# A change to a kernel

A Trainium2 kernel in raw Bass. Each change is traced through the code before it is run; then its result is given, and at the end why.

## The inputs

From the reference program:

~~~python
kernel_name = 'mk_conv_preact_d2_conv_nchw128_r4_5c31e9'
~~~

The reference program's inputs, by name, type and shape:

~~~text
x: float32 [4, 32, 64, 64]
L0_conv_conv_a_w: float32 [16, 32, 3, 3]
L0_conv_conv_a_b: float32 [16]
L0_conv_conv_b_w: float32 [16, 32, 3, 3]
L0_conv_conv_b_b: float32 [16]
L0_conv_bn_a_gamma: float32 [16]
L0_conv_bn_a_beta: float32 [16]
L0_conv_bn_a_mean: float32 [16]
L0_conv_bn_a_var: float32 [16]
L0_conv_bn_b_gamma: float32 [16]
L0_conv_bn_b_beta: float32 [16]
L0_conv_bn_b_mean: float32 [16]
L0_conv_bn_b_var: float32 [16]
L0_conv_att_a_w: float32 [1, 18, 1, 1]
L0_conv_att_a_b: float32 [1]
L0_conv_att_b_w: float32 [1, 18, 1, 1]
L0_conv_att_b_b: float32 [1]
L0_conv_att_bn_a_gamma: float32 [1]
L0_conv_att_bn_a_beta: float32 [1]
L0_conv_att_bn_a_mean: float32 [1]
L0_conv_att_bn_a_var: float32 [1]
L0_conv_att_bn_b_gamma: float32 [1]
L0_conv_att_bn_b_beta: float32 [1]
L0_conv_att_bn_b_mean: float32 [1]
L0_conv_att_bn_b_var: float32 [1]
L0_conv_attn_a_w: float32 [1, 4, 3, 3]
L0_conv_attn_b_w: float32 [1, 4, 3, 3]
L0_conv_scale1: float32 []
L0_conv_scale2: float32 []
L1_conv_offset_w: float32 [18, 32, 3, 3]
L1_conv_offset_b: float32 [18]
L1_conv_mod_w: float32 [9, 32, 3, 3]
L1_conv_mod_b: float32 [9]
L1_conv_weight: float32 [32, 32, 3, 3]
L1_conv_bias: float32 [32]
L1_conv_gamma: float32 [32]
L1_conv_beta: float32 [32]
~~~

## The kernel

This version passes the check below. Parts that the changes do not touch are left out, as marked.

~~~python
import concourse.bass as bass
from concourse import mybir
from contextlib import ExitStack
import numpy as np
B, C, H, W = 4, 32, 64, 64
NPIX = H * W
KK = 9
BR = C // 2
P128 = B * C
PAD_T = 2
XR, XC = H + 6, W + 2
AR = H + 2
CH_ROWS = 8
NCH = H // CH_ROWS
HH = H // 2
NQ = HH // CH_ROWS
NT = B * HH
NOFF = 27
NCOL = B * NOFF
ATT_ROWS = KK * B * 2
POS_ROWS = KK * 4
MAP_ROWS = ATT_ROWS + POS_ROWS
IMLEN = H * AR
NPART = 3
NXP = NPART * B
SELK = NXP * 2 + 2
KW = KK * C
G3 = 3 * C
GW = KK * G3
ZPIECE = 10
ZLEAD = 6
ZSLOTS = HH + ZLEAD
MAP_PARTS = ((0, 4, 5), (4, 6, 7), (6, 8, 8))
BR_EPS, ATT_EPS, GN_EPS, BN_EPS = 1e-3, 1e-5, 1e-5, 1e-5
BANK = 512
CREDIT = 4
V_CB, V_GAMMA, V_BETA, V_MEAN, V_VAR, V_ATTW, V_SCALE, V_DBIAS, V_DGAMMA, V_DBETA = range(10)
A_WGH, A_WGW, A_B, A_GAMMA, A_BETA, A_MEAN, A_VAR = range(7)
def conv_deform_kernel(nc, d, scratch, out):
    f32 = mybir.dt.float32
    bf16 = mybir.dt.bfloat16
    ALU = mybir.AluOpType
    ACT = mybir.ActivationFunctionType
    AX = mybir.AxisListType
    ds = bass.ds
    ctx = ExitStack()
    with ctx:
        def sb(name, shape, dt=f32):
            return ctx.enter_context(nc.sbuf_tensor(name, shape, dt))
        def sem(name):
            return ctx.enter_context(nc.semaphore(name))
# ... lines 52 to 60 left out
        offb = sb("offb", [P128, NCOL])
        rbias = sb("rbias", [P128, 3])
        warm = sb("warm", [P128, 6])
        avg4 = sb("avg4", [P128, P128])
# ... lines 65 to 71 left out
        wzp = sb("wzp", [P128, 2, KW], bf16)
        dist = sb("dist", [P128, 2, KK * W])
        hx = sb("hx", [P128, 2, KK, 2 * W])
        prod = sb("prod", [P128, 2, GW])
        reach = sb("reach", [P128, HH * B])
        reach_c = sb("reach_c", [P128, 2])
        reach_i = sb("reach_i", [1, NT], mybir.dt.int32)
        far_code = sb("far_code", [1, 2, 2 * NT])
        tile_code = sb("tile_code", [1, NT])
        next_far = sb("next_far", [1, NT + 1], mybir.dt.int32)
        far_r = sb("far_r", [P128, 1])
        far_w = sb("far_w", [P128, KK])
        far_u = sb("far_u", [P128, KK])
        far_s = sb("far_s", [P128, C])
        zreg = sb("zreg", [P128, ZSLOTS, KW])
        preg = sb("preg", [P128, KK * HH * W], bf16)
        areg = sb("areg", [P128, NPIX])
# ... lines 89 to 100 left out
        z_sb = zreg
# ... lines 102 to 120 left out
        ps = ctx.enter_context(nc.psum_tensor("ps", [P128, 8 * BANK], f32))
# ... lines 122 to 156 left out
        hx_zeroed = sem("hx_zeroed")
        hx_ready = sem("hx_ready")
        off_ready = sem("off_ready")
        off_saved = sem("off_saved")
# ... lines 161 to 164 left out
        mod_ready = sem("mod_ready")
        hya_ready = sem("hya_ready")
        hy_ready = sem("hy_ready")
        quarter_link = sem("quarter_link")
        split = sem("split")
        wz_loaded = sem("wz_loaded")
        wzp_ready = sem("wzp_ready")
        xparts_ready = sem("xparts_ready")
        xparts_stored = sem("xparts_stored")
        xs_loaded = sem("xs_loaded")
        zrow_made = sem("zrow_made")
        zrow_saved = sem("zrow_saved")
        dist_made = sem("dist_made")
        dist_ready = sem("dist_ready")
        g_ready = sem("g_ready")
        g_used = sem("g_used")
        acc_ready = sem("acc_ready")
        acc_final = sem("acc_final")
        outt_made = sem("outt_made")
        outt_saved = sem("outt_saved")
        bst_ready = sem("bst_ready")
        bmean_ready = sem("bmean_ready")
        bvar_in = sem("bvar_in")
        bvar_ready = sem("bvar_ready")
        bnc_ready = sem("bnc_ready")
# ... lines 190 to 206 left out
        def per_tile(ap):
            return ap.rearrange("p (y b k) -> p y b k", y=HH, b=B)
        dist_ps = ps[:, 0:KK * W]
        TAPS = (range(0, BANK // G3), range(BANK // G3, KK))
        def g_ps(u, h):
            at = (2 + 2 * u + h) * BANK
            return ps[:, at:at + len(TAPS[h]) * G3].rearrange("p (k r o) -> p k r o", r=3, o=C)
        tp_ps = ps[0:NPART * B * KK, 4 * BANK:5 * BANK].bitcast(bf16)
        far_ps = ps[:, 2 * BANK:2 * BANK + KW]
        def z_ps(u):
            return ps[:, (6 + u) * BANK:(6 + u) * BANK + KW]
        def pair(row):
            return xpad[:, ds(row, 2, step=HH), :]
        def col(i, n=P128):
            return small[0:n, i:i + 1]
        MV, RSTD, BS, BB, MV2, RSTD2, MVB, SQ, MEANB, DB, VARB, SC, SH, T0, T1 = \
            0, 2, 3, 4, 5, 7, 8, 10, 11, 12, 13, 14, 15, 16, 17
        ROOT_IN, ROOT_OUT, ROOT_TMP = 40, 44, 48
        PX_DMAS = 2 * KK
        NLATE = 2 * B + 5
        LOADS = [(q * CH_ROWS + (ZLEAD if q else 0), (q + 1) * CH_ROWS + ZLEAD) for q in range(NQ)]
        PIECES = [(q * ZPIECE, min((q + 1) * ZPIECE, ZSLOTS)) for q in range(NQ)]
        NORM1 = NCH // 2
        block = ctx.enter_context(nc.Block())
        FAR = H + 2
        FAR1 = 128
        def far_rows(eng, tile, turn):
            tiles, turns, code = (eng.alloc_register(n) for n in ("far_tiles", "far_turn", "far_code"))
            eng.reg_mov(tiles, 0)
            eng.reg_mov(turns, 0)
            eng.reg_load(code, next_far[0:1, 0:1])
            with eng.While(lambda: eng.snap(code, min_val=0, max_val=NT * FAR1) < NT * FAR1):
                now = eng.snap(code, min_val=0, max_val=NT * FAR1 - 1)
                t = eng.snap(now // FAR1, min_val=0, max_val=NT - 1)
                reach_t = eng.snap(now % FAR1, min_val=1, max_val=FAR)
                y, b = eng.snap(t // B, min_val=0, max_val=HH - 1), eng.snap(t % B, min_val=0, max_val=B - 1)
                tile(b, y, eng.snap(tiles, min_val=0, max_val=NT))
                eng.reg_add(tiles, tiles, 1)
                with eng.Fori(1, reach_t + 1) as e:
                    n = eng.snap(turns, min_val=0, max_val=2 * NT * FAR)
                    for i, sign in enumerate((1, -1)):
                        turn(b, y, e + 1, sign, n + i)
                    eng.reg_add(turns, turns, 2)
                eng.reg_load(code, next_far[0:1, ds(t + 1, 1)])
        @block.sync
        def _(sync):
# ... lines 253 to 272 left out
            sync.dma_start(sel[:, :, :], d["sel"].bitcast(bf16)).then_inc(late_loaded, 16)
            for i, (c0, c1, saved) in enumerate(MAP_PARTS):
                sync.wait_ge(att_saved, saved + CREDIT)
                n0, n1 = c0 * CH_ROWS * AR, min(c1 * CH_ROWS * AR, IMLEN - 2)
                for t in range(KK):
                    o = (t // 3) * AR + t % 3
# ... lines 279 to 281 left out
            sync.dma_start(px[SELK - 2:SELK, :, :], d["prow"].bitcast(bf16)).then_inc(px_ready, 16)
            def store_parts(q):
                sync.wait_ge(xparts_ready, 2 * (q + 1))
                for b in range(B):
                    sync.dma_start(scratch.rearrange("(b q c) f -> b c q f", b=B, q=NPART)
                                   [b, :, :, PIECES[q][0] * P128:PIECES[q][1] * P128],
                                   xparts[b * C:(b + 1) * C, :, PIECES[q][0] * P128:PIECES[q][1] * P128])\
                        .then_inc(xparts_stored, 16)
            def load_piece(b, q):
                f0, f1 = LOADS[q][0] * P128, LOADS[q][1] * P128
                rows = scratch.rearrange("(b r) f -> b r f", b=B)[ds(b, 1), :, f0:f1]\
                    .rearrange("b r f -> (b r) f")
                sync.dma_start(xs_sb[0:NPART * C, f0:f1], rows).then_inc(xs_loaded, 16)
                sync.dma_start(xs_sb[NPART * C:P128, f0:f1], rows[0:C, :]).then_inc(xs_loaded, 16)
            def regroup_offsets(q):
                n = CH_ROWS * W
                sync.wait_ge(px_ready, 16 * (1 + q * PX_DMAS))
                sync.wait_ge(tp_saved, q + 1 + CREDIT)
                for g in range(2):
                    for k in range(KK):
                        sync.dma_start(px[g * NXP:(g + 1) * NXP, k, q * n:(q + 1) * n],
                                       tpart[k * NXP:(k + 1) * NXP,
                                             g * HH * W + q * n:g * HH * W + (q + 1) * n])\
                            .then_inc(px_ready, 16)
            for q in range(NQ - 1):
                regroup_offsets(q)
                store_parts(q)
            sync.wait_ge(off_ready, HH + CREDIT)
            sync.wait_ge(xparts_stored, 16 * B * (NQ - 1))
            load_piece(0, 0)
            store_parts(NQ - 1)
            regroup_offsets(NQ - 1)
            for q in range(1, NQ):
                sync.wait_ge(xs_loaded, 32 * q)
                if q == NQ - 1:
                    sync.wait_ge(xparts_stored, 16 * B * NQ)
                load_piece(0, q)
            with sync.Fori(1, B) as b:
                for q in range(NQ):
                    sync.wait_ge(zrow_made, b * ZSLOTS + (LOADS[q][1] - ZSLOTS + CREDIT))
                    sync.sem_inc(load_turns, 1)
                    sync.wait_ge(xs_loaded, b * (32 * NQ) + 32 * q)
                    sync.sem_inc(load_turns, 1)
                    load_piece(b, q)
            for c in range(NCH):
                sync.wait_ge(res_ready, c + 1)
                sync.dma_start(out[:, c * BANK:(c + 1) * BANK], x_sb[:, c * BANK:(c + 1) * BANK])\
                    .then_inc(stored, 16)
            sync.wait_ge(stored, 16 * NCH)
        @block.gpsimd
        def _(pool):
            pool.memset(w0[:, :, :], 0.0).then_inc(w0_zeroed, 1)
# ... lines 334 to 336 left out
            pool.memset(attpad, 0.0).then_inc(attpad_zeroed, 1)
            pool.memset(hx[:, :, :, :], 0.0).then_inc(hx_zeroed, 1)
            def stage_row(slot, row):
                for dx in range(3):
                    pool.tensor_copy(stage[:, slot, dx, :].rearrange("p (g x) -> p g x", g=2),
                                     pair(row)[:, :, dx:dx + W]).then_inc(row_staged, 1)
            pool.wait_ge(norm2, 2)
# ... lines 344 to 346 left out
            pool.wait_ge(norm2, 4)
            with pool.Fori(1, HH // 4) as iy:
                y = iy * 4
                for u in range(4):
                    pool.wait_ge(off_ready, y + (u - 1 + CREDIT))
                    pool.sem_inc(pool_turns, 1)
                    stage_row((u + 1) % 4, y + (u + 1 + PAD_T))
            far_row = pool.alloc_register("far_row")
            def far_stage(b, y, row, sign, n):
                pool.wait_ge(far_zmade, n + CREDIT)
                pool.sem_inc(pool_turns, 1)
                for ky in range(3):
                    for g in range(2):
                        at = y + (g * HH + ky - 1 + PAD_T) + (row if sign > 0 else row * -1)
                        pool.reg_alu(far_row, at + FAR, FAR + PAD_T - 1, ALU.max)
                        pool.reg_alu(far_row, far_row, FAR + PAD_T + H, ALU.min)
                        pool.reg_alu(far_row, far_row, FAR, ALU.subtract)
                        r = pool.snap(far_row, min_val=PAD_T - 1, max_val=PAD_T + H)
                        pool.tensor_copy(far_x[:, ky, g * W:(g + 1) * W],
                                         xpad[:, ds(r, 1), 1:1 + W].rearrange("p a x -> p (a x)"))\
                            .then_inc(far_staged, 1)
            pool.wait_ge(reach_ready, 2)
            pool.wait_ge(px_ready, 16 * (1 + NQ * PX_DMAS))
            far_rows(pool, lambda b, y, n: None, far_stage)
        @block.tensor
        def _(pe):
            pe.wait_ge(norm1, 1)
            pe.wait_ge(w0_loaded, 16 * B)
            def conv_chunk(c, u):
                for t in range(KK):
                    rows = xpad[:, ds(c * CH_ROWS + (PAD_T - 1 + t // 3), CH_ROWS), t % 3:t % 3 + W]
                    mm = pe.matmul(ps[:, u * BANK:(u + 1) * BANK], w0[:, t, :], rows,
                                   start=t == 0, stop=t == KK - 1)
                mm.then_inc(conv_ready, 1)
            def att_chunk(c, u):
                pe.wait_ge(f_ready, c + (1 + CREDIT))
                pe.wait_ge(att_saved, c + (CREDIT - 1))
                pe.matmul(ps[0:B * 2, (2 + u) * BANK:(3 + u) * BANK], attw[:, :],
                          f_sb[:, ds(c * BANK, BANK)], start=True, stop=True).then_inc(att_ready, 1)
            def map_chunk(c, u):
                pe.wait_ge(sig_ready, c + (CREDIT - 1))
                rows = im2col[:, ds(c * (CH_ROWS * AR), CH_ROWS * AR)]\
                    .rearrange("p (r x) -> p r x", x=AR)[:, :, 0:W]
                pe.matmul(ps[:, (4 + u) * BANK:(5 + u) * BANK], mapw[:, :], rows,
                          start=True, stop=True).then_inc(map_ready, 1)
# ... lines 392 to 416 left out
            def conv_quarter(q):
                for u in range(CH_ROWS):
                    rows = q * (3 * CH_ROWS) + u * 3
                    if not (isinstance(rows, int) and rows == 0):
                        pe.wait_ge(row_staged, rows)
                    pe.wait_ge(off_saved, q * CH_ROWS + (u - 4 + CREDIT + 1))
                    for t in range(KK):
                        mm = pe.matmul(ps[:, (u % 4) * BANK:(u % 4) * BANK + NCOL],
                                       stage[:, (u + t // 3 - 1) % 4, t % 3, :],
                                       woff[:, t, :], start=t == 0, stop=t == KK - 1)
                    mm.then_inc(off_ready, 1)
            def parts_quarter(q):
                pe.wait_ge(parts_ready, q + 1)
                pe.wait_ge(tp_saved, q + CREDIT)
                for i in range(CH_ROWS):
                    mm = pe.transpose(tp_ps[:, i * P128:(i + 1) * P128],
                                      parts[:, ds(q * CH_ROWS + i, 1), :, :, :]
                                      .rearrange("p y k q b -> p (y k q b)"), identh[:, :])
                mm.then_inc(tp_ready, 1)
            pe.wait_ge(first_staged, 9)
            conv_quarter(0)
            with pe.Fori(1, NQ) as q:
                conv_quarter(q)
                parts_quarter(q - 1)
            pe.wait_ge(reach_in, NQ)
            pe.transpose(ps[:, 6 * BANK:6 * BANK + P128], reach[:, :], identf[:, :]).then_inc(reach_t, 1)
            parts_quarter(NQ - 1)
            pe.wait_ge(reach_col, 1)
            pe.matmul(ps[0:1, 7 * BANK:7 * BANK + P128], reach_c[:, 1:2], identf[:, :],
                      start=True, stop=True).then_inc(reach_row, 1)
            pe.wait_ge(reach_read, 1)
            def distance(b, y):
                w = sel[:, ds(b, 1), :].rearrange("p a n -> p (a n)")
                first = BANK // W
                for k0, k1 in ((first, KK), (0, first)):
                    mm = pe.matmul(dist_ps[:, k0 * W:k1 * W], w, px[:, k0:k1, ds(y * W, W)],
                                   start=True, stop=True)
                mm.then_inc(dist_made, 1)
            def z_row(b, n, u):
                pe.wait_ge(zrow_saved, b * ZSLOTS + n + (CREDIT - 1))
                for i in range(2):
                    mm = pe.matmul(z_ps(u), xs_sb[:, ds(n * P128, P128)], wzp[:, i, :],
                                   start=i == 0, stop=i == 1)
                mm.then_inc(zrow_made, 1)
            pe.wait_ge(wzp_ready, 4)
            pe.wait_ge(px_ready, 16 * (1 + PX_DMAS))
            distance(0, 0)
            pe.wait_ge(dist_ready, 1)
            distance(0, 1)
            with pe.Fori(0, B) as b:
                pe.wait_ge(xs_loaded, b * (32 * NQ) + 32)
                for j in range(ZLEAD):
                    z_row(b, j, j % 2)
                with pe.Fori(0, NQ) as q:
                    pe.wait_ge(xs_loaded, b * (32 * NQ) + (q * 32 + 32))
                    pe.wait_ge(px_ready, ((q + 1) % NQ) * (16 * PX_DMAS) + 16 * (1 + PX_DMAS))
                    with pe.Fori(q * (CH_ROWS // 2), q * (CH_ROWS // 2) + CH_ROWS // 2) as iy:
                        y = iy * 2
                        for u in range(2):
                            pe.wait_ge(dist_ready, b * HH + y + (u + 2))
                            distance(b + (y + (u + 2)) // HH, (y + (u + 2)) % HH)
                            z_row(b, y + (ZLEAD + u), u)
                            pe.wait_ge(hx_ready, b * (2 * HH) + y * 2 + (2 * u + 2))
                            pe.wait_ge(g_used, b * HH + y + (u - 1 + CREDIT))
                            pe.wait_ge(zrow_saved, b * ZSLOTS + y + (u + 5 + CREDIT))
                            for h in range(2):
                                for i, k in enumerate(TAPS[h]):
                                    mm = pe.matmul(g_ps(u, h)[:, i, :, :], hx[:, u, k, :],
                                                   z_sb[:, ds(y + (u + k // 3), 3), k * C:(k + 1) * C],
                                                   start=True, stop=True)
                            mm.then_inc(g_ready, 1)
            def far_tile(b, y, n):
                pe.wait_ge(dist_ready, n + (NT + 2))
                distance(b, y)
            def far_turn(b, y, row, sign, n):
                pe.wait_ge(far_staged, n * 6 + 6)
                for ky in range(3):
                    s = slice(ky * 3 * C, (ky + 1) * 3 * C)
                    mm = pe.matmul(z_ps(0)[:, s], far_x[:, ky, :],
                                   wz[:, ds(b, 1), s], start=True, stop=True)
                mm.then_inc(far_zmade, 1)
                pe.wait_ge(far_zsaved, n + 1)
                pe.wait_ge(far_used, n + CREDIT)
                for k in range(KK):
                    mm = pe.matmul(far_ps[:, k * C:(k + 1) * C], hx[:, 0, k, :],
                                   far_z[:, k * C:(k + 1) * C], start=True, stop=True)
                mm.then_inc(far_made, 1)
            pe.wait_ge(acc_ready, NT)
            pe.wait_ge(px_ready, 16 * (1 + NQ * PX_DMAS))
            far_rows(pe, far_tile, far_turn)
            pe.wait_ge(acc_final, 1)
            pe.wait_ge(dist_ready, NT + 2)
            for c in range(NCH):
                if c >= 2:
                    pe.wait_ge(outt_saved, c - 1)
                for i in range(4):
                    mm = pe.transpose(ps[:, (c % 2) * BANK + i * P128:(c % 2) * BANK + (i + 1) * P128],
                                      acc[:, 4 * c + i, :, :].rearrange("p b o -> p (b o)"), identf[:, :])
                mm.then_inc(outt_made, 1)
            pe.wait_ge(bst_ready, 1)
            pe.matmul(ps[:, 2 * BANK:2 * BANK + 1], avg4[:, :], col(MVB), start=True, stop=True)\
                .then_inc(bmean_ready, 1)
            pe.wait_ge(bvar_in, 1)
            pe.matmul(ps[:, 3 * BANK:3 * BANK + 1], avg4[:, :], col(SQ), start=True, stop=True)\
                .then_inc(bvar_ready, 1)
        @block.scalar
        def _(act):
# ... lines 524 to 532 left out
            def root(i, n=P128, w=1):
                act.wait_ge(root_in, i + 1)
                act.activation(small[0:n, ROOT_OUT:ROOT_OUT + w], small[0:n, ROOT_IN:ROOT_IN + w],
                               ACT.Sqrt).then_inc(root_done, 1)
# ... lines 537 to 541 left out
            def save_branches(c, u):
                act.wait_ge(conv_ready, c + 1)
                act.activation(f_sb[:, ds(c * BANK, BANK)], ps[:, u * BANK:(u + 1) * BANK],
                               ACT.Identity, bias=col(BB), scale=col(BS)).then_inc(f_ready, 1)
            def sigmoid_map(c, u):
                act.wait_ge(map_ready, c + 1)
                act.wait_ge(sig_used, c + (CREDIT - 1))
                act.activation(sig[:, u, :], ps[:, (4 + u) * BANK:(5 + u) * BANK], ACT.Sigmoid)\
                    .then_inc(sig_ready, 1)
            with act.Fori(0, NCH // 2 - 1) as ic:
                for u in range(2):
                    save_branches(ic * 2 + u, u)
# ... lines 554 to 562 left out
            act.wait_ge(rbias_ready, 3)
            with act.Fori(0, NQ) as q:
                rows = ds(q * CH_ROWS, CH_ROWS)
                act.wait_ge(off_saved, q * CH_ROWS + (CH_ROWS + CREDIT))
                act.activation(mod_v[:, rows], mod_v[:, rows], ACT.Sigmoid).then_inc(mod_ready, 1)
                for r in range(3):
                    act.activation(per_tile(hy[:, r, :])[:, rows], oy_v[:, rows], ACT.Abs,
                                   bias=rbias[:, r:r + 1]).then_inc(hya_ready, 1)
                act.wait_ge(tp_ready, q + 1)
                dst = tpart[0:NPART * B * KK, :].rearrange("p (g y x) -> p g y x", g=2, x=W)
                act.activation(dst[:, :, rows, :], tp_ps.rearrange("p (y g x) -> p g y x", y=CH_ROWS, g=2),
                               ACT.Copy).then_inc(tp_saved, 1)
            def distance(t, u):
                act.wait_ge(dist_made, t + 1)
                act.activation(dist[:, u, :], dist_ps, ACT.Abs).then_inc(dist_ready, 1)
            def weights(t, u):
                act.wait_ge(dist_ready, t + 1)
                act.wait_ge(g_ready, t + (CREDIT - 1))
                for g in range(2):
                    s = slice(g * W, (g + 1) * W)
                    act.activation(hx[s, u, :, s], dist[s, u, :].rearrange("p (k x) -> p k x", k=KK),
                                   ACT.Relu, bias=rbias[s, 0:1], scale=-1.0).then_inc(hx_ready, 1)
            def save_z(n, slot, u):
                act.wait_ge(zrow_made, n + (1 + CREDIT))
                act.activation(z_sb[:, ds(slot, 1), :], z_ps(u), ACT.Copy).then_inc(zrow_saved, 1)
            act.wait_ge(hx_zeroed, 1)
            act.wait_ge(xparts_stored, 16 * B * NQ)
            distance(0, 0)
            weights(0, 0)
            distance(1, 1)
            with act.Fori(0, B) as b:
                for j in range(ZLEAD):
                    save_z(b * ZSLOTS + j, j, j % 2)
                with act.Fori(0, HH // 2) as iy:
                    y = iy * 2
                    for u in range(2):
                        weights(b * HH + y + (u + 1), (u + 1) % 2)
                        save_z(b * ZSLOTS + y + (ZLEAD + u), y + (ZLEAD + u), u)
                        distance(b * HH + y + (u + 2), u)
            def far_tile(b, y, n):
                act.wait_ge(dist_made, n + (NT + 3))
                act.activation(dist[:, 0, :], dist_ps, ACT.Abs).then_inc(dist_ready, 1)
                act.wait_ge(dist_ready, n + (NT + 3))
                for g in range(2):
                    s = slice(g * W, (g + 1) * W)
                    act.activation(hx[s, 0, :, s], dist[s, 0, :].rearrange("p (k x) -> p k x", k=KK),
                                   ACT.Relu, bias=rbias[s, 0:1], scale=-1.0).then_inc(hx_ready, 1)
            def far_turn(b, y, row, sign, n):
                act.wait_ge(far_zmade, n + (1 + CREDIT))
                act.activation(far_z[:, :], z_ps(0), ACT.Copy).then_inc(far_zsaved, 1)
            act.wait_ge(reach_ready, 2)
            far_rows(act, far_tile, far_turn)
            act.activation(warm[:, 5:6], warm[:, 0:1], ACT.Sqrt).then_inc(warmed, 1)
            for c in range(NCH):
                act.wait_ge(outt_made, c + 1)
                dst = out_t.rearrange("p (g y x) -> p g y x", g=2, x=W)
                act.activation(dst[:, :, 4 * c:4 * c + 4, :],
                               ps[:, (c % 2) * BANK:(c % 2 + 1) * BANK]
                               .rearrange("p (y g x) -> p g y x", y=4, g=2),
                               ACT.Identity, bias=vec[:, V_DBIAS:V_DBIAS + 1]).then_inc(outt_saved, 1)
            root(4)
            act.wait_ge(bnc_ready, 1)
            for c in range(NCH):
                act.activation(out_t[:, c * BANK:(c + 1) * BANK], out_t[:, c * BANK:(c + 1) * BANK],
                               ACT.Relu, bias=col(SH), scale=col(SC)).then_inc(relu_ready, 1)
        @block.vector
        def _(vector):
            links = 0
            roots = 0
            def chain(ins):
                nonlocal links
                links += 1
                ins.then_inc(vchain, 1)
                vector.wait_ge(vchain, links)
            def rstd(dst, var, eps):
                nonlocal roots
                n, w = dst.shape
                v, r, t = (small[0:n, i:i + w] for i in (ROOT_IN, ROOT_OUT, ROOT_TMP))
                vector.tensor_scalar(v, var, eps, None, ALU.add).then_inc(root_in, 1)
                roots += 1
                vector.wait_ge(root_done, roots)
                chain(vector.reciprocal(dst, r))
                chain(vector.tensor_tensor(t, dst, dst, ALU.mult))
                chain(vector.scalar_tensor_tensor(t, t, -0.5, v, ALU.mult, ALU.mult))
                chain(vector.scalar_tensor_tensor(dst, t, 1.5, dst, ALU.add, ALU.mult))
            vector.memset(warm[:, :], 1.0).then_inc(warm_in, 1)
            for s_ in (far_zmade, far_used, f_ready, att_saved, sig_ready, sig_used, off_ready, off_saved, tp_saved,
                       zrow_made, zrow_saved, g_ready, g_used):
                vector.sem_inc(s_, CREDIT)
            for r in range(3):
                vector.memset(rbias[:, r:r + 1], 1.0 - r).then_inc(rbias_ready, 1)
            for c in range(NCH):
                if c % 2 == 0:
                    vector.wait_ge(x_loaded[c // 2], 16)
                vector.bn_stats(stats[:, c, :], x_sb[:, c * BANK:(c + 1) * BANK]).then_inc(st_ready, 1)
            vector.wait_ge(st_ready, NCH)
            chain(vector.bn_aggr(small[:, MV:MV + 2], stats[:, :, :]))
            rstd(col(RSTD), col(MV + 1), GN_EPS)
            vector.wait_ge(xpad_zeroed, 1)
            inner = xpad[:, PAD_T:PAD_T + H, 1:1 + W]
            x3 = x_sb[:, :].rearrange("p (y x) -> p y x", y=H)
            ends = [0] + [min((2 * i + 3) * CH_ROWS + 1, H) for i in range(NORM1)]
            for r0, r1 in zip(ends[:-1], ends[1:]):
                vector.tensor_scalar(inner[:, r0:r1, :], x3[:, r0:r1, :], col(MV), col(RSTD),
# ... lines 667 to 677 left out
            R = MAP_ROWS
# ... lines 679 to 681 left out
            M_ATT, M_GH, M_GW, M_PR, M_ONE = (rowm[:, i:i + 1] for i in range(5))
# ... lines 683 to 710 left out
            def save_att(c, u):
                vector.wait_ge(att_ready, c + 1)
                vector.tensor_copy(att3[:, ds(c * CH_ROWS + 1, CH_ROWS), 1:1 + W],
                                   ps[0:B * 2, (2 + u) * BANK:(3 + u) * BANK]
                                   .rearrange("p (r x) -> p r x", x=W)).then_inc(att_saved, 1)
# ... lines 716 to 752 left out
            def link(ins, q, n):
                ins.then_inc(quarter_link, 1)
                vector.wait_ge(quarter_link, q * links_q + (n + 1))
# ... lines 756 to 773 left out
            def offsets(q):
                y = q * CH_ROWS
                for u in range(CH_ROWS):
# ... lines 777 to 780 left out
                    if u % 2 == 0:
                        split_rows(q, u // 2)
                vector.wait_ge(off_saved, y + (CH_ROWS + CREDIT))
                rows = ds(y, CH_ROWS)
                vector.tensor_reduce(reach[:, :].rearrange("p (y b) -> p y b", b=B)[:, rows],
                                     oy_v[:, rows], AX.X, ALU.max,
                                     apply_absolute_value=True).then_inc(reach_in, 1)
                rest = hyt[:, 0:CH_ROWS * B * KK].rearrange("p (y b k) -> p y b k", y=CH_ROWS, b=B)
                part = [parts[:, rows, :, i, :].rearrange("p y k b -> p y b k") for i in range(NPART)]
                link(vector.tensor_copy(part[0], ox_v[:, rows]), q, 0)
# ... lines 791 to 793 left out
            def vertical_weights(q):
                rows = ds(q * CH_ROWS, CH_ROWS)
                vector.wait_ge(mod_ready, q + 1)
                for r in range(3):
                    hyr = per_tile(hy[:, r, :])[:, rows]
                    vector.wait_ge(hya_ready, q * 3 + (r + 1))
                    link(vector.tensor_scalar(hyr, hyr, -1.0, 0.0, ALU.add, ALU.min), q, 3 + r)
                    vector.scalar_tensor_tensor(hyr, hyr, -2.0, mod_v[:, rows], ALU.mult, ALU.mult)\
                        .then_inc(hy_ready, 1)
            vector.wait_ge(norm2, 4)
            with vector.Fori(0, NQ - 1) as q:
                offsets(q)
                vertical_weights(q)
            offsets(NQ - 1)
            vector.wait_ge(reach_t, 1)
            chain(vector.tensor_reduce(reach_c[:, 0:1], ps[:, 6 * BANK:6 * BANK + P128], AX.X, ALU.max))
# ... lines 810 to 813 left out
            vector.tensor_copy(reach_i[:, :], ps[0:1, 7 * BANK:7 * BANK + P128]).then_inc(reach_read, 1)
            vertical_weights(NQ - 1)
            vector.wait_ge(reach_read, 1)
            chain(vector.tensor_copy(far_code[:, 1, 0:NT], reach_i[:, :]))
            chain(vector.memset(far_code[:, 0, :], float(FAR1 * NT)))
            chain(vector.tensor_tensor(tile_code[:, :], tile_code[:, :], far_code[:, 1, 0:NT], ALU.add))
            chain(vector.scalar_tensor_tensor(far_code[:, 0, 0:NT], far_code[:, 1, 0:NT], 1.0,
                                              tile_code[:, :], ALU.min, ALU.mult))
            chain(vector.tensor_scalar(far_code[:, 0, 0:NT], far_code[:, 0, 0:NT], float(FAR1 * NT),
                                       None, ALU.add))
            chain(vector.memset(far_code[:, 1, NT:2 * NT], float(FAR1 * NT)))
            for i in range(7):
                a_, b_ = far_code[:, i % 2, :], far_code[:, 1 - i % 2, :]
                chain(vector.tensor_tensor(b_[:, 0:NT], a_[:, 0:NT], a_[:, 1 << i:NT + (1 << i)], ALU.min))
            vector.tensor_copy(next_far[:, :], far_code[:, 1, 0:NT + 1]).then_inc(reach_ready, 2)
            vector.wait_ge(hy_ready, NQ * 3)
            with vector.Fori(0, B) as b:
                with vector.Fori(0, HH // 2) as iy:
                    y = iy * 2
                    for u in range(2):
                        t = b * HH + y + u
                        wv = hy[:, :, ds(y * (B * KK) + b * KK + u * (B * KK), KK)]\
                            .rearrange("p r k -> p k r").unsqueeze(3).to_broadcast([P128, KK, 3, C])
                        vector.wait_ge(g_ready, b * HH + y + (u + 1 + CREDIT))
                        pv = prod[:, u, :].rearrange("p (k r o) -> p k r o", k=KK, r=3)
                        for h in range(2):
                            k0, k1 = TAPS[h][0], TAPS[h][-1] + 1
                            mul = vector.tensor_tensor(pv[:, k0:k1], g_ps(u, h), wv[:, k0:k1], ALU.mult)
                        mul.then_inc(g_used, 1)
                        vector.wait_ge(g_used, b * HH + y + (u + 1 + CREDIT))
                        vector.tensor_reduce(acc[:, ds(y + u, 1), ds(b, 1), :],
                                             prod[:, u, :].rearrange("p (n o) -> p o n", o=C),
                                             AX.X, ALU.add).then_inc(acc_ready, 1)
            def far_tile(b, y, n):
                vector.memset(far_r[:, :], 1.0).then_inc(far_turns, 1)
            def far_turn(b, y, row, sign, n):
                oy = offs[:, ds(y, 1), ds(b * NOFF, KK)].rearrange("p a k -> p (a k)")
                mod = offs[:, ds(y, 1), ds(b * NOFF + 2 * KK, KK)].rearrange("p a k -> p (a k)")
                if sign > 0:
                    vector.drain()
                    vector.tensor_scalar(far_r[:, :], far_r[:, :], 1.0, None, ALU.add)
                vector.drain()
                vector.tensor_scalar(far_w[:, :], oy, far_r[:, :], 2.0,
                                     ALU.subtract if sign > 0 else ALU.add, ALU.mult)
                vector.drain()
                vector.tensor_scalar(far_u[:, :], far_w[:, :], -1.0, -2.0, ALU.mult, ALU.add)
                vector.drain()
                vector.scalar_tensor_tensor(far_w[:, :], far_w[:, :], -2.0, far_u[:, :],
                                            ALU.add, ALU.max)
                vector.drain()
                vector.scalar_tensor_tensor(far_w[:, :], far_w[:, :], 0.0, mod, ALU.min, ALU.mult)
                vector.drain()
                vector.wait_ge(far_made, n + 1)
                vector.tensor_tensor(far_p[:, :].rearrange("p (k o) -> p k o", o=C),
                                     far_ps.rearrange("p (k o) -> p k o", o=C),
                                     far_w[:, :].unsqueeze(2).to_broadcast([P128, KK, C]),
                                     ALU.mult).then_inc(far_used, 1)
                vector.drain()
                vector.tensor_reduce(far_s[:, :], far_p[:, :].rearrange("p (k o) -> p o k", o=C),
                                     AX.X, ALU.add)
                vector.drain()
                here = acc[:, ds(y, 1), ds(b, 1), :].rearrange("p a c o -> p (a c o)")
                vector.tensor_tensor(here, here, far_s[:, :], ALU.subtract)
                vector.drain()
            vector.wait_ge(reach_ready, 2)
            vector.wait_ge(acc_ready, NT)
            far_rows(vector, far_tile, far_turn)
            vector.drain().then_inc(acc_final, 1)
# ... lines 882 to 906 left out
def _lay_out(i):
# ... lines 908 to 911 left out
    def bf(v):
        return (np.ascontiguousarray(v, f).view(np.uint32) >> 16).astype(np.uint16)
# ... lines 914 to 922 left out
    d["vec"] = np.tile(np.stack(cols, 1), (B, 1))
    ow, ob = L1("offset_w"), L1("offset_b")
    d["woff"] = taps(np.concatenate([ow[0::2], ow[1::2], L1("mod_w")])).transpose(1, 2, 0)
    d["offb"] = np.tile(np.concatenate([ob[0::2], ob[1::2], L1("mod_b")]), (P128, B))
# ... lines 927 to 930 left out
    d["attp"] = np.tile(np.array(per, f).T[None], (MAP_ROWS, 1, 1))
    tap = np.concatenate([np.repeat(np.arange(KK), B * 2), np.repeat(np.arange(KK), 4)])
    chan = np.concatenate([np.zeros(ATT_ROWS, int), np.tile([1, 2, 3, 0], KK)])
    attn = np.stack([taps(L0("attn_a_w"))[0], taps(L0("attn_b_w"))[0]])
    d["attt"] = np.stack([attn[:, 0, tap], attn[:, chan, tap]]).transpose(2, 0, 1)
    kind = np.concatenate([np.zeros(ATT_ROWS, int), np.tile([1, 2, 3, 4], KK)])
# ... lines 937 to 939 left out
    rb = np.concatenate([np.tile(np.repeat(np.arange(B), 2), KK), np.full(POS_ROWS, -1)])
    rbr = np.concatenate([np.tile([0, 1], KK * B), np.full(POS_ROWS, -1)])
# ... lines 942 to 973 left out
def kernel(**inputs):
# ... lines 975 to 979 left out
    for name, v in data.items():
        arrays[f"in_{name}"] = v
        aps[name] = nc.dram_tensor(f"in_{name}", v.shape, mybir.dt.from_np(v.dtype),
                                   kind="ExternalInput").ap()
    out = nc.dram_tensor("out", (P128, NPIX), mybir.dt.float32, kind="ExternalOutput").ap()
    scratch = nc.dram_tensor("scratch", (B * NPART * C, ZSLOTS * P128), mybir.dt.bfloat16).ap()
# ... lines 986 to 989 left out
~~~

## The check

Each version is built for the chip and then run in the instruction-level simulator with its race detector on. The run must end, and the outputs must be finite and agree with the reference within bounds. A version can fail by a data race, a semaphore race, a deadlock, NaN or inf, wrong values, a read of memory that it has not written, or a refusal by the build. The simulator fills memory that was never written with NaN and refuses most reads of bytes that still belong to an earlier tile.

## Change 1, to the kernel above

~~~diff
--- before.py
+++ after.py
@@ -27,6 +27,7 @@
 KW = KK * C
 G3 = 3 * C
 GW = KK * G3
+STEPS = 4
 ZPIECE = 10
 ZLEAD = 6
 ZSLOTS = HH + ZLEAD
@@ -174,6 +175,8 @@
         xs_loaded = sem("xs_loaded")
         zrow_made = sem("zrow_made")
         zrow_saved = sem("zrow_saved")
+        lead_made = sem("lead_made")
+        lead_saved = sem("lead_saved")
         dist_made = sem("dist_made")
         dist_ready = sem("dist_ready")
         g_ready = sem("g_ready")
@@ -303,22 +306,23 @@
                                        tpart[k * NXP:(k + 1) * NXP,
                                              g * HH * W + q * n:g * HH * W + (q + 1) * n])\
                             .then_inc(px_ready, 16)
-            for q in range(NQ - 1):
+            for q in range(NQ - 2):
+                store_parts(q)
                 regroup_offsets(q)
-                store_parts(q)
+            store_parts(NQ - 2)
             sync.wait_ge(off_ready, HH + CREDIT)
             sync.wait_ge(xparts_stored, 16 * B * (NQ - 1))
             load_piece(0, 0)
             store_parts(NQ - 1)
-            regroup_offsets(NQ - 1)
+            for q in range(NQ - 2, NQ):
+                regroup_offsets(q)
+            sync.wait_ge(xparts_stored, 16 * B * NQ)
             for q in range(1, NQ):
                 sync.wait_ge(xs_loaded, 32 * q)
-                if q == NQ - 1:
-                    sync.wait_ge(xparts_stored, 16 * B * NQ)
                 load_piece(0, q)
             with sync.Fori(1, B) as b:
                 for q in range(NQ):
-                    sync.wait_ge(zrow_made, b * ZSLOTS + (LOADS[q][1] - ZSLOTS + CREDIT))
+                    sync.wait_ge(zrow_made, b * HH + ((q + 1) * CH_ROWS - HH + 2))
                     sync.sem_inc(load_turns, 1)
                     sync.wait_ge(xs_loaded, b * (32 * NQ) + 32 * q)
                     sync.sem_inc(load_turns, 1)
@@ -452,41 +456,52 @@
                     mm = pe.matmul(dist_ps[:, k0 * W:k1 * W], w, px[:, k0:k1, ds(y * W, W)],
                                    start=True, stop=True)
                 mm.then_inc(dist_made, 1)
-            def z_row(b, n, u):
-                pe.wait_ge(zrow_saved, b * ZSLOTS + n + (CREDIT - 1))
+            def z_row(n, u):
                 for i in range(2):
                     mm = pe.matmul(z_ps(u), xs_sb[:, ds(n * P128, P128)], wzp[:, i, :],
                                    start=i == 0, stop=i == 1)
-                mm.then_inc(zrow_made, 1)
+                return mm
             pe.wait_ge(wzp_ready, 4)
             pe.wait_ge(px_ready, 16 * (1 + PX_DMAS))
             distance(0, 0)
-            pe.wait_ge(dist_ready, 1)
+            pe.wait_ge(dist_ready, 2)
             distance(0, 1)
             with pe.Fori(0, B) as b:
                 pe.wait_ge(xs_loaded, b * (32 * NQ) + 32)
+                pe.wait_ge(zrow_saved, b * HH + CREDIT)
                 for j in range(ZLEAD):
-                    z_row(b, j, j % 2)
+                    if j >= 2:
+                        pe.wait_ge(lead_saved, b * ZLEAD + (j - 1))
+                    z_row(j, j % 2).then_inc(lead_made, 1)
                 with pe.Fori(0, NQ) as q:
+                    pe.wait_ge(lead_saved, b * ZLEAD + ZLEAD)
                     pe.wait_ge(xs_loaded, b * (32 * NQ) + (q * 32 + 32))
                     pe.wait_ge(px_ready, ((q + 1) % NQ) * (16 * PX_DMAS) + 16 * (1 + PX_DMAS))
-                    with pe.Fori(q * (CH_ROWS // 2), q * (CH_ROWS // 2) + CH_ROWS // 2) as iy:
-                        y = iy * 2
-                        for u in range(2):
-                            pe.wait_ge(dist_ready, b * HH + y + (u + 2))
-                            distance(b + (y + (u + 2)) // HH, (y + (u + 2)) % HH)
-                            z_row(b, y + (ZLEAD + u), u)
-                            pe.wait_ge(hx_ready, b * (2 * HH) + y * 2 + (2 * u + 2))
-                            pe.wait_ge(g_used, b * HH + y + (u - 1 + CREDIT))
-                            pe.wait_ge(zrow_saved, b * ZSLOTS + y + (u + 5 + CREDIT))
+                    with pe.Fori(q * (CH_ROWS // STEPS), (q + 1) * (CH_ROWS // STEPS)) as iy:
+                        y = pe.snap(iy * STEPS, min_val=0, max_val=HH - STEPS)
+                        y4 = pe.snap((y + STEPS) % HH, min_val=0, max_val=HH - STEPS)
+                        b4 = pe.snap(b + (y + STEPS) // HH, min_val=0, max_val=B)
+                        turn = [pe.snap(b * HH + y + (i + 3), min_val=3, max_val=NT + 3)
+                                for i in range(STEPS)]
+                        for i in range(STEPS):
+                            u = i % 2
+                            pe.wait_ge(dist_ready, turn[i])
+                            if i + 2 < STEPS:
+                                distance(b, y + (i + 2))
+                            else:
+                                distance(b4, y4 + (i + 2 - STEPS))
+                            pe.wait_ge(zrow_saved, turn[i])
+                            z_row(y + (ZLEAD + i), u).then_inc(zrow_made, 1)
+                            pe.wait_ge(hx_ready, turn[i])
+                            pe.wait_ge(g_used, turn[i])
                             for h in range(2):
-                                for i, k in enumerate(TAPS[h]):
-                                    mm = pe.matmul(g_ps(u, h)[:, i, :, :], hx[:, u, k, :],
-                                                   z_sb[:, ds(y + (u + k // 3), 3), k * C:(k + 1) * C],
+                                for j, k in enumerate(TAPS[h]):
+                                    mm = pe.matmul(g_ps(u, h)[:, j, :, :], hx[:, u, k, :],
+                                                   z_sb[:, ds(y + (i + k // 3), 3), k * C:(k + 1) * C],
                                                    start=True, stop=True)
                             mm.then_inc(g_ready, 1)
             def far_tile(b, y, n):
-                pe.wait_ge(dist_ready, n + (NT + 2))
+                pe.wait_ge(dist_ready, n + (NT + 3))
                 distance(b, y)
             def far_turn(b, y, row, sign, n):
                 pe.wait_ge(far_staged, n * 6 + 6)
@@ -505,7 +520,7 @@
             pe.wait_ge(px_ready, 16 * (1 + NQ * PX_DMAS))
             far_rows(pe, far_tile, far_turn)
             pe.wait_ge(acc_final, 1)
-            pe.wait_ge(dist_ready, NT + 2)
+            pe.wait_ge(dist_ready, NT + 3)
             for c in range(NCH):
                 if c >= 2:
                     pe.wait_ge(outt_saved, c - 1)
@@ -572,41 +587,53 @@
                 dst = tpart[0:NPART * B * KK, :].rearrange("p (g y x) -> p g y x", g=2, x=W)
                 act.activation(dst[:, :, rows, :], tp_ps.rearrange("p (y g x) -> p g y x", y=CH_ROWS, g=2),
                                ACT.Copy).then_inc(tp_saved, 1)
-            def distance(t, u):
-                act.wait_ge(dist_made, t + 1)
+            def distance(u):
                 act.activation(dist[:, u, :], dist_ps, ACT.Abs).then_inc(dist_ready, 1)
-            def weights(t, u):
-                act.wait_ge(dist_ready, t + 1)
-                act.wait_ge(g_ready, t + (CREDIT - 1))
+            def weights(u):
                 for g in range(2):
                     s = slice(g * W, (g + 1) * W)
-                    act.activation(hx[s, u, :, s], dist[s, u, :].rearrange("p (k x) -> p k x", k=KK),
-                                   ACT.Relu, bias=rbias[s, 0:1], scale=-1.0).then_inc(hx_ready, 1)
-            def save_z(n, slot, u):
-                act.wait_ge(zrow_made, n + (1 + CREDIT))
-                act.activation(z_sb[:, ds(slot, 1), :], z_ps(u), ACT.Copy).then_inc(zrow_saved, 1)
+                    relu = act.activation(hx[s, u, :, s],
+                                          dist[s, u, :].rearrange("p (k x) -> p k x", k=KK),
+                                          ACT.Relu, bias=rbias[s, 0:1], scale=-1.0)
+                relu.then_inc(hx_ready, 1)
             act.wait_ge(hx_zeroed, 1)
-            act.wait_ge(xparts_stored, 16 * B * NQ)
-            distance(0, 0)
-            weights(0, 0)
-            distance(1, 1)
+            act.wait_ge(dist_made, 1)
+            distance(0)
+            act.wait_ge(dist_ready, 2)
+            weights(0)
+            act.wait_ge(dist_made, 2)
+            distance(1)
             with act.Fori(0, B) as b:
+                act.wait_ge(xparts_stored, 16 * B * (NQ - 1))
                 for j in range(ZLEAD):
-                    save_z(b * ZSLOTS + j, j, j % 2)
-                with act.Fori(0, HH // 2) as iy:
-                    y = iy * 2
-                    for u in range(2):
-                        weights(b * HH + y + (u + 1), (u + 1) % 2)
-                        save_z(b * ZSLOTS + y + (ZLEAD + u), y + (ZLEAD + u), u)
-                        distance(b * HH + y + (u + 2), u)
+                    act.wait_ge(lead_made, b * ZLEAD + (j + 1))
+                    act.activation(z_sb[:, j, :], z_ps(j % 2), ACT.Copy).then_inc(lead_saved, 1)
+                with act.Fori(0, NQ) as q:
+                    act.wait_ge(xparts_stored, (q + (NQ - 1)) // NQ * (16 * B) + 16 * B * (NQ - 1))
+                    with act.Fori(q * (CH_ROWS // STEPS), (q + 1) * (CH_ROWS // STEPS)) as iy:
+                        y = act.snap(iy * STEPS, min_val=0, max_val=HH - STEPS)
+                        turn = [act.snap(b * HH + y + (i + 3), min_val=3, max_val=NT + 3)
+                                for i in range(STEPS)]
+                        for i in range(STEPS):
+                            u = i % 2
+                            act.wait_ge(dist_made, turn[i])
+                            distance(u)
+                            act.wait_ge(dist_ready, turn[i])
+                            act.wait_ge(g_ready, turn[i])
+                            weights(1 - u)
+                            act.wait_ge(zrow_made, turn[i])
+                            act.activation(z_sb[:, ds(y + (ZLEAD + i), 1), :], z_ps(u), ACT.Copy)\
+                                .then_inc(zrow_saved, 1)
             def far_tile(b, y, n):
                 act.wait_ge(dist_made, n + (NT + 3))
                 act.activation(dist[:, 0, :], dist_ps, ACT.Abs).then_inc(dist_ready, 1)
-                act.wait_ge(dist_ready, n + (NT + 3))
+                act.wait_ge(dist_ready, n + (NT + 4))
                 for g in range(2):
                     s = slice(g * W, (g + 1) * W)
-                    act.activation(hx[s, 0, :, s], dist[s, 0, :].rearrange("p (k x) -> p k x", k=KK),
-                                   ACT.Relu, bias=rbias[s, 0:1], scale=-1.0).then_inc(hx_ready, 1)
+                    relu = act.activation(hx[s, 0, :, s],
+                                          dist[s, 0, :].rearrange("p (k x) -> p k x", k=KK),
+                                          ACT.Relu, bias=rbias[s, 0:1], scale=-1.0)
+                relu.then_inc(hx_ready, 1)
             def far_turn(b, y, row, sign, n):
                 act.wait_ge(far_zmade, n + (1 + CREDIT))
                 act.activation(far_z[:, :], z_ps(0), ACT.Copy).then_inc(far_zsaved, 1)
@@ -647,8 +674,10 @@
                 chain(vector.scalar_tensor_tensor(dst, t, 1.5, dst, ALU.add, ALU.mult))
             vector.memset(warm[:, :], 1.0).then_inc(warm_in, 1)
             for s_ in (far_zmade, far_used, f_ready, att_saved, sig_ready, sig_used, off_ready, off_saved, tp_saved,
-                       zrow_made, zrow_saved, g_ready, g_used):
+                       zrow_saved, g_used):
                 vector.sem_inc(s_, CREDIT)
+            for s_, n in ((dist_ready, 1), (hx_ready, 2), (zrow_made, 2), (g_ready, 3)):
+                vector.sem_inc(s_, n)
             for r in range(3):
                 vector.memset(rbias[:, r:r + 1], 1.0 - r).then_inc(rbias_ready, 1)
             for c in range(NCH):
@@ -834,7 +863,7 @@
                         t = b * HH + y + u
                         wv = hy[:, :, ds(y * (B * KK) + b * KK + u * (B * KK), KK)]\
                             .rearrange("p r k -> p k r").unsqueeze(3).to_broadcast([P128, KK, 3, C])
-                        vector.wait_ge(g_ready, b * HH + y + (u + 1 + CREDIT))
+                        vector.wait_ge(g_ready, b * HH + y + (u + 1 + 3))
                         pv = prod[:, u, :].rearrange("p (k r o) -> p k r o", k=KK, r=3)
                         for h in range(2):
                             k0, k1 = TAPS[h][0], TAPS[h][-1] + 1
~~~

### Trace

1. The diff, in order.
- `STEPS = 4`; new semaphores `lead_made` and `lead_saved`.
- Sync: order of `store_parts` and `regroup_offsets`, a full `xparts_stored` wait before the later loads, and a new threshold on `zrow_made`.
- PE: lead rows counted on the new semaphores; main loop unrolled by four, with registers `y`, `y4`, `b4`, `turn`; banks 0-1 (distance), 2-5 (g), 6-7 (z).
- Far thresholds on `dist_ready` raised by one.
- ACT: same loop shape, `xparts_stored` wait split, one `hx_ready` increment per weights.
- Vector: credits dist_ready 1, hx_ready 2, zrow_made 2, g_ready 3; zrow_saved and g_used keep 4; the `g_ready` wait changes its credit to 3.

2. Sync order. It now runs store 0, regroup 0, store 1, regroup 1, store 2, then waits `off_ready` 36 and `xparts_stored` 192, load(0,0), store 3, regroup 2, regroup 3. Can 192 be met by store 3? No: twelve DMAs are issued before the wait and store 3 only after it, so 192 means all twelve are complete. load(0,0) reads rows 0..13, in pieces 0 and 1. Later loads wait 256, stricter than before. Does a printed producer of these waits need px? `offsets` and the conv quarters do not, and tp_saved comes from ACT's quarter loop, so no printed cycle forms.

3. Reload of xs_sb. Trip b=1, q=0 waits 32+8-32+2 = 10: credit 2 and eight main rows, the last reading xs row 13; piece 0 is rows 0..13. q=3 waits 34: 32 rows, up to row 37. b=3, q=1 waits 96+16-32+2 = 82: 64 old rows plus 16, up to row 21, matching piece (14,22). Lead rows precede the main rows on PE, whose matmuls complete in program order.

4. z banks. Lead j=0,1 waits `zrow_saved` b*32+4: every earlier main row is saved. Lead j=2 waits b*6+1, so lead 0 is saved; j=5 waits b*6+4, so lead 3 is saved. Main row n (n = b*32+y+i) waits n+3 against credit 4, so n-1 rows are saved, through n-2, the last user of that bank. For the first two rows of each b the users are leads 4 and 5, covered by `lead_saved, b * ZLEAD + ZLEAD`. No PE write meets an ACT read in bank 6 or 7.

5. z_sb reads. Local row r reads slots r to r+4. With main rows through r-2 saved, slots reach 6+r-2 = r+4, exact. At r=0 and r=1 the lead slots 0..5 cover 0..5. At r=31 slot 35 is the top. The next b's save of slot j waits `lead_made`, which PE raises after its earlier matmuls have completed.

6. Distance pipeline. PE distances are numbered 0,1 outside and n+2 in trip n. PE waits dist_ready n+3 with credit 1: n+2 distances, through n+1, so dist_ps has been read. ACT waits dist_made n+3: distance n+2 is written. Trip n=0 waits 3, n=64 waits 67, n=127 waits 130; total made 130. At y=28, i=2, `y4` = 0 and `b4` = b+1, row 0; i=3 gives row 1. At b=3 this is sel index 4, as the former expression also gave. The turn maximum, 130, is within 131.

7. ACT weights. After issuing distance n+2 ACT waits dist_ready n+3: could distance n+2 stand in for n+1? All these increments come from ACT, strict FIFO in the Trainium skill's PSUM page, so count n+2 is distances 0..n+1. The semaphore supplies the visibility that queue order alone does not. Credits: vector's `sem_inc` lines precede the rbias memsets, and ACT waits `rbias_ready` 3 before these loops, so a late credit cannot substitute.

8. hx reuse. weights(n+1) waits g_ready n+3, credit 3: g through n-1, the last reader of hx[1-u]. PE waits hx_ready n+3, credit 2: n+1 weights. Only the second Relu increments; the first is ahead of it on the strict FIFO, so the count stands for both halves. dist[u] rewritten at n+2 was read by weights(n), earlier on the same FIFO.

9. g banks and vector. Vector waits n+1+3 with credit 3: g(n) done. PE waits g_used n+3, credit 4: n-1 used, through n-2, which used the same pair of banks. Bank 4, formerly tp_ps, is first rewritten after hx_ready, behind ACT's last tp copy.

10. Deadlock trial. PE at trip n issues distance n+2, needing ACT distance n+1 from the previous trip; ACT then makes weights(n+1), needing g(n-1); PE makes z row n, needing save n-2; then g(n) needs weights(n), made one trip earlier. ACT's save n needs only z row n. At the change of b, PE waits for all 32 saves, which ACT makes without further PE work. No cycle.

11. Far part. dist_ready after the loops is 1+130 = 131 = NT+3, the PE wait at n=0 and the final wait with no far tile. ACT waits n+NT+4 = 132 after its own increment. dist_made n+NT+3 = 131 is unchanged and right. Far hx reads follow far_zsaved, which ACT raises after both Relus.

12. The shortened `xparts_stored` wait. ACT writes slots 0..13 after only 192, and slots 14 on after 256. If xparts shares zreg, could store 3 still be reading under those slots? Slots 0..13 are bytes 0..16127 (1152 each). If xparts is packed with part stride 9728 bytes, piece 3 of part 0 starts 7680 bytes into it. An overlap then needs xparts to start below byte 8448 of zreg. The aliasing lines (102 to 120) are left out, so the start cannot be settled; the printed lines do not show an overlap. For q>=1 PE's xs_loaded 64 also follows the 256 wait. The distances and weights moved before the wait write only dist and hx as separately declared.

13. tpart and px. Regroup 2 moves later, but PE's px waits still gate: q=0 needs quarter 1 (distance rows up to 9), q=1 quarter 2, q=2 quarter 3. tp_saved thresholds 7 and 8 are unchanged. No reader gets ahead.

14. Forecast. Every renumbered count balances on first, middle and last trips. The riskiest new access is ACT saving slots 6..13 while store 3 may be in flight; the split 192/256 wait guards it, resting on a placement that is not printed, so a data race is the main alternative. Expected: a pass.

Verdict before the run: it passes the check (chance of passing: 70 in 100).

### Result

The version failed with a data race.

~~~text
RaceCondition: Single-core race (core 0)
WRITE(dist) without proper synchronization with prior op READ(dist) which is Activation instruction #63, but this WRITE is only synchronized with Activation instructions through #62.
Prior Instruction I-2166 : ACT Activation wait:S[g_ready]>=R[Activation_tmp_2160] out=[dt.float32@hx_set+1152:[[2304, 64], [128, 9], [1, 64]]] in=[dt.float32@dist_set+576:[[1152, 64], [1, 576]], dt.float32@rbias_set:[[3, 64], [1, 1]], -1, 0] func=ActivationFunctionType.Relu 
Current Instruction I-2181 : ACT Activation wait:S[dist_made]>=R[Activation_tmp_2178] out=[dt.float32@dist_set+576:[[1152, 128], [1, 576]]] in=[dt.float32@ps_set:[[4096, 128], [1, 576]], 0, 1, 0] func=ActivationFunctionType.Abs  update:S[dist_ready]++1
~~~

## Trying a fix

I-2166, cited as #63, is the first Relu of `weights(1 - u)` in trip 0: it reads `dist[:, 1]`. I-2181 is `distance(u)` of trip 1, overwriting that half. Its wait for `dist_made` 4 reaches back through PE's `dist_ready` 4 only to distance 2, issued just before those Relus, likely #62. The change moved `distance(u)` ahead of `weights(1 - u)`; formerly its completion covered the preceding Relus. FIFO order alone is not accepted. Trip n needs weights(n) finished: `hx_ready` n+3 with credit 2, which is `turn[i]`. An ACT wait keeps the new order. The same slip follows the loops: weights(128) and the last z save follow distance 129, so `dist_ready` NT+3 covers neither before far work or output writes. Waiting for `zrow_saved` NT+CREDIT covers both.

~~~diff
--- before.py
+++ after.py
@@ -617,4 +617,5 @@
                         for i in range(STEPS):
                             u = i % 2
+                            act.wait_ge(hx_ready, turn[i])
                             act.wait_ge(dist_made, turn[i])
                             distance(u)
@@ -639,4 +640,5 @@
                 act.activation(far_z[:, :], z_ps(0), ACT.Copy).then_inc(far_zsaved, 1)
             act.wait_ge(reach_ready, 2)
+            act.wait_ge(zrow_saved, NT + CREDIT)
             far_rows(act, far_tile, far_turn)
             act.activation(warm[:, 5:6], warm[:, 0:1], ACT.Sqrt).then_inc(warmed, 1)
~~~

Trip 0 needs `hx_ready` 3, credit 2 plus weights(0); trip 127 needs 130, credit 2 plus 128 weights. All are issued earlier on ACT, so no cycle forms. `zrow_saved` ends at 4 + 128 = 132, exactly the new wait. Later far tiles are already ordered through `far_zsaved` and PE. The remaining risk is a second race in left-out aliases: slots 7 to 13 against store 3, or buffers affected by the later regroups. Chance of passing: 80 in 100.

The patched version passed the check.

The run confirms that the ACT wait on `hx_ready` cures the race while keeping the new order; the patched version was not run on a chip. It gives up starting the next Abs before the preceding Relus finish. The `zrow_saved` line guards the first far Abs, but no run tested it alone. It also holds that Abs for the last z save, more than `dist` needs; whether output writes need it rests on unprinted placement.

## Why change 1 failed

The rule is the checker's: a write after a read needs an observed completion even when both instructions are on ACT. Before the change, the `dist_ready` wait inside `weights` observed the Abs issued after the previous Relus, and so protected the half overwritten next. The Trainium skill's PSUM page gives ScalarE a strict FIFO, and a Relu and a Copy lie between the pair, so harm on a chip is unproven.

The trace in hindsight. Step 8 met the failing pair and closed it wrongly: "dist[u] rewritten at n+2 was read by weights(n), earlier on the same FIFO." It assumed queue order was enough, though step 7 had just written that the semaphore supplies visibility that queue order alone does not. Asking which wait observes the Relus before `distance(u)` would have shown it: `relu.then_inc(hx_ready, 1)` had no waiter on ACT, and PE's `hx_ready` wait lags one weights behind.

Step 6 showed that distance n+1 had read `dist_ps`; it did not look at the readers of the `dist` half being overwritten.

Step 11 recounted the far thresholds correctly but never asked what orders the first far Abs after weights 128. Between far tiles the `far_zsaved` wait on PE supplies the order.

Step 12's worry about `xparts` is untouched by the repair, and the patched version passed the simulator. The counts 10, 82 and 131 recount correctly.

To carry over. When a change reorders instructions on one engine that share a buffer, name the wait that observes the last reader's completion before the overwrite; here a later instruction's completion had been doing that job, and the new order put it before the reader.
